# Broadcast of the softmax reciprocals moved from TensorE transposes and ScalarE copies to DMAs through a DRAM scratch tensor

A Trainium2 kernel in raw Bass, reviewed for correctness before it was run.

## The reference

~~~python
import numpy as np
import jax
import jax.numpy as jnp
def _softmax(x, axis=-1):
    return jax.nn.softmax(x, axis=axis)
def _gelu(x):
    return jax.nn.gelu(x, approximate=True)
def _silu(x):
    return jax.nn.silu(x)
def _sigmoid(x):
    return jax.nn.sigmoid(x)
def _layernorm(x, axis=-1, eps=1e-05):
    m = jnp.mean(x, axis=axis, keepdims=True)
    v = jnp.var(x, axis=axis, keepdims=True)
    return (x - m) / jnp.sqrt(v + eps)
def _scatter_add(tgt, idx, src, axis=0):
    return tgt.at[idx].add(src)
def _segment_sum(src, seg, n):
    return jax.ops.segment_sum(src, seg, n)
kernel_name = 'mk_conv_seq_d1_conv_nchw256_r2_2ba782'
def setup_inputs(seed: int=0):
    np.random.seed(seed)
    _w = jnp.asarray
    def _rec_inputs():
        import jax
        import jax.numpy as jnp
        _gk = jax.random.key(seed)
        x = -0.0002928 + 1 * jax.random.normal(jax.random.fold_in(_gk, 1), (4, 128, 32, 32), jnp.float32)
        return x
    x = _rec_inputs()
    def _L0_conv_setup():
        import jax, jax.numpy as jnp
        import numpy as np
        GN_GROUPS = 8
        GN_EPS = 1e-05
        def _group_norm(x, w, b):
            B, C, H, W = x.shape
            g = x.reshape(B, GN_GROUPS, C // GN_GROUPS, H * W)
            mean = g.mean(axis=(2, 3), keepdims=True)
            var = g.var(axis=(2, 3), keepdims=True)
            g = (g - mean) * jax.lax.rsqrt(var + GN_EPS)
            h = g.reshape(B, C, H * W)
            return h * w[None, :, None] + b[None, :, None]
        key = jax.random.key(seed)
        ks = jax.random.split(key, 11)
        B, C, H, W = (4, 128, 32, 32)
        s = 1.0 / np.sqrt(C)
        inp = {'x': jax.random.normal(ks[0], (B, C, H, W), dtype=jnp.float32), 'gn_w': jnp.ones((C,), jnp.float32), 'gn_b': jnp.zeros((C,), jnp.float32), 'qw': jax.random.normal(ks[1], (C, C), jnp.float32) * s, 'qb': jnp.zeros((C,), jnp.float32), 'kw': jax.random.normal(ks[2], (C, C), jnp.float32) * s, 'kb': jnp.zeros((C,), jnp.float32), 'vw': jax.random.normal(ks[3], (C, C), jnp.float32) * s, 'vb': jnp.zeros((C,), jnp.float32), 'pw': jax.random.normal(ks[4], (C, C), jnp.float32) * s, 'pb': jnp.zeros((C,), jnp.float32)}
        return inp
    _L0_conv_all = _L0_conv_setup()
    _L0_conv_in = {k: v for k, v in _L0_conv_all.items() if k in ('gn_w', 'gn_b', 'qw', 'qb', 'kw', 'kb', 'vw', 'vb', 'pw', 'pb')}
    del _L0_conv_all
    return {'x': x, 'L0_conv_gn_w': _L0_conv_in['gn_w'], 'L0_conv_gn_b': _L0_conv_in['gn_b'], 'L0_conv_qw': _L0_conv_in['qw'], 'L0_conv_qb': _L0_conv_in['qb'], 'L0_conv_kw': _L0_conv_in['kw'], 'L0_conv_kb': _L0_conv_in['kb'], 'L0_conv_vw': _L0_conv_in['vw'], 'L0_conv_vb': _L0_conv_in['vb'], 'L0_conv_pw': _L0_conv_in['pw'], 'L0_conv_pb': _L0_conv_in['pb']}
def reference(x, L0_conv_gn_w, L0_conv_gn_b, L0_conv_qw, L0_conv_qb, L0_conv_kw, L0_conv_kb, L0_conv_vw, L0_conv_vb, L0_conv_pw, L0_conv_pb):
    import jax
    import jax.numpy as jnp
    def _L0_conv_ref(x, gn_w, gn_b, qw, qb, kw, kb, vw, vb, pw, pb):
        import jax, jax.numpy as jnp
        import numpy as np
        GN_GROUPS = 8
        GN_EPS = 1e-05
        def _group_norm(x, w, b):
            B, C, H, W = x.shape
            g = x.reshape(B, GN_GROUPS, C // GN_GROUPS, H * W)
            mean = g.mean(axis=(2, 3), keepdims=True)
            var = g.var(axis=(2, 3), keepdims=True)
            g = (g - mean) * jax.lax.rsqrt(var + GN_EPS)
            h = g.reshape(B, C, H * W)
            return h * w[None, :, None] + b[None, :, None]
        B, C, H, W = x.shape
        h = _group_norm(x, gn_w, gn_b)
        q = jnp.einsum('oc,bcn->bon', qw, h) + qb[None, :, None]
        k = jnp.einsum('oc,bcn->bon', kw, h) + kb[None, :, None]
        v = jnp.einsum('oc,bcn->bon', vw, h) + vb[None, :, None]
        attn = jnp.einsum('bcn,bcm->bnm', q, k) / jnp.sqrt(jnp.asarray(C, x.dtype))
        attn = jax.nn.softmax(attn, axis=-1)
        out = jnp.einsum('bnm,bcm->bcn', attn, v)
        out = jnp.einsum('oc,bcn->bon', pw, out) + pb[None, :, None]
        return x + out.reshape(B, C, H, W)
    def _gn(v, G=32, eps=1e-05):
        B_, C_, H_, W_ = v.shape
        g = v.reshape(B_, G, C_ // G, H_, W_)
        m = jnp.mean(g, axis=(2, 3, 4), keepdims=True)
        s = jnp.var(g, axis=(2, 3, 4), keepdims=True)
        return ((g - m) / jnp.sqrt(s + eps)).reshape(v.shape)
    def _ln_c(v, eps=1e-06):
        m = jnp.mean(v, axis=1, keepdims=True)
        s = jnp.var(v, axis=1, keepdims=True)
        return (v - m) / jnp.sqrt(s + eps)
    def _ln_t(v, eps=1e-05):
        m = jnp.mean(v, axis=-1, keepdims=True)
        s = jnp.var(v, axis=-1, keepdims=True)
        return (v - m) / jnp.sqrt(s + eps)
    def _to_tokens(v):
        B_, C_, H_, W_ = v.shape
        return v.reshape(B_, C_, H_ * W_).transpose(0, 2, 1)
    def _from_tokens(t, like):
        B_, C_, H_, W_ = like.shape
        return t.transpose(0, 2, 1).reshape(B_, C_, H_, W_)
    x = _L0_conv_ref(x, L0_conv_gn_w, L0_conv_gn_b, L0_conv_qw, L0_conv_qb, L0_conv_kw, L0_conv_kb, L0_conv_vw, L0_conv_vb, L0_conv_pw, L0_conv_pb)
    return x
_drawn_inputs = setup_inputs
def setup_inputs(seed=0):
    import zlib
    import numpy as np
    out = dict(_drawn_inputs(seed))
    spreads = {'L0_conv_gn_w': (1.0, 0.2),
     'L0_conv_gn_b': (0.0, 0.1),
     'L0_conv_qb': (0.0, 0.734),
     'L0_conv_kb': (0.0, 0.8),
     'L0_conv_vb': (0.0, 0.1),
     'L0_conv_pb': (0.0, 0.1)}
    factors = {}
    for name, (base, spread) in spreads.items():
        noise = np.random.default_rng([zlib.crc32(name.encode()), seed]).standard_normal(out[name].shape)
        drawn = base * np.exp(spread * noise) if base else spread * noise
        out[name] = jnp.asarray(drawn.astype(out[name].dtype))
    for name, factor in factors.items():
        out[name] = (out[name] * factor).astype(out[name].dtype)
    return out
~~~

## The kernel before

This version passed the check below.

~~~python
from contextlib import ExitStack
import concourse.bass as bass
from concourse import mybir
from concourse.alu_op_type import AluOpType as ALU
F32 = mybir.dt.float32
F32R = mybir.dt.float32r
ACT = mybir.ActivationFunctionType
P = 128
Q = 32
NQ = P // Q
GROUPS = 8
EPS = 1e-5
BANK = 512
GC = 4
LAG = 7
VSPLIT = (3, 3, 2)
def build(nc, x, vectors, weights, out):
    B, C, N = x.shape
    CH = N // P
    KT = N // P
    CQ = GC * Q
    HALVES = N // BANK
    PT = KT // 2
    VP = len(VSPLIT)
    VFIRST = [sum(VSPLIT[:k]) for k in range(VP)]
    SCALE = float(C) ** -0.5
    CPG = C // GROUPS
    STEPS = B * CH
    L = B - 1
    NG = STEPS // GC
    MOVED_GROUPS = NG - 1
    DIRECT = GC * MOVED_GROUPS
    UNITS = GC * MOVED_GROUPS
    UW = 2 * CQ
    PN = 2 * P
    PW1 = P + 1
    assert B == 4 and C == P and HALVES == 2 and CH == 8 and KT == CH and sum(VSPLIT) == KT
    with ExitStack() as ctx:
        def sb(name, shape, dt=F32):
            return ctx.enter_context(nc.sbuf_tensor(name, shape, dt))
        def psum(name, shape):
            return ctx.enter_context(nc.psum_tensor(name, shape, F32))
        def sem(name):
            return ctx.enter_context(nc.semaphore(name))
        w_in = sb("w_in", [P, 4, P])
        QW, KW, PW, VW = range(4)
        cols = sb("cols", [P, 6])
        GNW, GNB, QB, KB, VB, PB = range(6)
        ident = sb("ident", [P, P])
        group_mean = sb("group_mean", [P, P])
        deviation = sb("deviation", [P, P])
        minus_half = sb("minus_half", [P, 1])
        warm = sb("warm", [P, 1])
        wa_hi = sb("wa_hi", [P, P], F32R)
        wa_lo = sb("wa_lo", [P, P], F32R)
        wpv = sb("wpv", [P, P + 3])
        g_bias = wpv[:, P + 1:P + 2]
        row_const = wpv[:, P + 2:P + 3]
        out_bias = sb("out_bias", [P, 1])
        bn = sb("bn", [P, HALVES, 6])
        chan = sb("chan", [P, 2])
        neg_mean = sb("neg_mean", [P, 1])
        cvar = sb("cvar", [P, 1])
        gvar = sb("gvar", [P, 1])
        rstd = sb("rstd", [P, 1])
        gscale = sb("gscale", [P, 1])
        gshift = sb("gshift", [P, 1])
        h = sb("h", [P, N])
        h_hi = sb("h_hi", [P, 2, N], F32R)
        h_lo = sb("h_lo", [P, 2, N], F32R)
        g_hi = sb("g_hi", [P, N], F32R)
        g_lo = sb("g_lo", [P, N], F32R)
        v = sb("v", [P, 3, KT, P])
        row_term = sb("row_term", [P, 2, CH])
        s_sb = sb("s_sb", [P, 3, N])
        rowmin = sb("rowmin", [P, CH])
        den = sb("den", [P, 2, GC])
        rden = sb("rden", [P, 2, GC])
        rden_bc = sb("rden_bc", [P, 2, BANK])
        xb = sb("xb", [P, B, N])
        pT = sb("pT", [P, 2, NQ, KT, CQ])
        blocks = [sb("blocks0", [P, NQ, KT, GC, Q]), sb("blocks1", [P, NQ, KT, GC, Q])]
        x_sb = sb("x_sb", [P, B, N])
        pair_T = sb("pair_T", [P, 2, KT, 2, P])
        S = psum("S", [P, 2, N])
        ACC = psum("ACC", [P, 2, BANK])
        A0 = psum("A0", [P, BANK])
        A1 = psum("A1", [P, BANK])
        pair_out = [ACC[:, 1, 0:PN], S[:, 1, 0:PN]]
        PROD_V, PROD_ROW, PROD_G, PROD_C, PROD_B = 0, P, P + 1, P + 2, P + 3
        product_a = S[:, 0, 0:P]
        x0_loaded = [sem(f"x0_loaded{f}") for f in range(HALVES)]
        x1_loaded, xs_loaded, w_loaded, cols_loaded = map(sem, ("x1_loaded", "xs_loaded", "w_loaded", "cols_loaded"))
        ident_ready, gm_ready, dev_ready, half_ready = map(sem, ("ident_ready", "gm_ready", "dev_ready", "half_ready"))
        prod_psum, wa_hi_ready, wa_lo_ready = map(sem, ("prod_psum", "wa_hi_ready", "wa_lo_ready"))
        wpv_ready, bias_ready = map(sem, ("wpv_ready", "bias_ready"))
        bn_ready, chan_ready, dmean_psum, neg_mean_ready = map(sem, ("bn_ready", "chan_ready", "dmean_psum", "neg_mean_ready"))
        cvar_ready, gvar_psum, gvar_ready, rstd_ready = map(sem, ("cvar_ready", "gvar_psum", "gvar_ready", "rstd_ready"))
        gscale_ready, gshift_ready = map(sem, ("gscale_ready", "gshift_ready"))
        h0_ready = [sem(f"h0_ready{f}") for f in range(HALVES)]
        h_ready, h_hi_ready, h0_lo_ready, h_lo_ready = map(sem, ("h_ready", "h_hi_ready", "h0_lo_ready", "h_lo_ready"))
        g0_hi_first, g0_lo_first = map(sem, ("g0_hi_first", "g0_lo_first"))
        g_psum, g_hi_ready, g_lo_ready = map(sem, ("g_psum", "g_hi_ready", "g_lo_ready"))
        v_psum, v_ready, row_ready = map(sem, ("v_psum", "v_ready", "row_ready"))
        xb_ready = sem("xb_ready")
        scores_psum, rowmin_ready, probs_ready, blocks_ready = map(sem, ("scores_psum", "rowmin_ready", "probs_ready", "blocks_ready"))
        moved = [[sem(f"moved{k}_{a}") for a in range(NQ)] for k in range(2)]
        MOVED = 16 * NQ
        part_done = sem("part_done")
        rden_ready, bc_psum, bc_ready = map(sem, ("rden_ready", "bc_psum", "bc_ready"))
        normed_ready, out_ready, stored = map(sem, ("normed_ready", "out_ready", "stored"))
        tp_psum, pair_done = map(sem, ("tp_psum", "pair_done"))
        pair_ready = [sem(f"pair_ready{f}") for f in range(HALVES)]
        pair_normed, pair_out_ready = map(sem, ("pair_normed", "pair_out_ready"))
        block = ctx.enter_context(nc.Block())
        @block.sync
        def _(sp):
            def move_group(g):
                sp.wait_ge(blocks_ready, GC * (g + 1))
                if g > 1:
                    sp.wait_ge(part_done, GC * (g - 1))
                for a in range(NQ):
                    for j in range(NQ):
                        sp.dma_start(pT[Q * j:Q * (j + 1), g % 2, a].rearrange("p t n -> p (t n)"),
                                     blocks[g % 2][Q * a:Q * (a + 1), j].rearrange("p t c q -> p (t c q)"))\
                          .then_inc(moved[g % 2][a], 16)
            def store_group(g):
                sp.wait_ge(out_ready, g + 1)
                b, f = g // 2, g % 2
                sp.dma_start(out[b, :, BANK * f:BANK * (f + 1)], xb[:, b, BANK * f:BANK * (f + 1)]).then_inc(stored, 16)
            for f in range(HALVES):
                cs = slice(BANK * f, BANK * (f + 1))
                sp.dma_start(x_sb[:, 0, cs], x[0, :, cs]).then_inc(x0_loaded[f], 16)
            sp.dma_start(x_sb[:, 1, :], x[1]).then_inc(x1_loaded, 16)
            sp.dma_start(x_sb[:, 2:B, :], x[2:B].rearrange("b c n -> c b n")).then_inc(xs_loaded, 16)
            for g in range(MOVED_GROUPS):
                move_group(g)
                if g > 2:
                    store_group(g - 3)
            for g in range(MOVED_GROUPS - 3, MOVED_GROUPS - 1):
                store_group(g)
            for r in range(2):
                sp.wait_ge(pair_out_ready, r + 1)
                cs = slice(BANK + PN * r, BANK + PN * (r + 1))
                sp.dma_start(out[L, :, cs], xb[:, L, cs]).then_inc(stored, 16)
                if r == 0:
                    store_group(MOVED_GROUPS - 1)
            sp.wait_ge(stored, 16 * (MOVED_GROUPS + 2))
        @block.tensor
        def _(pe):
            def group_deviations(b):
                pe.wait_ge(chan_ready, b + 1)
                if b > 1:
                    pe.wait_ge(bc_ready, 2 * b - 3)
                pe.matmul(A0[:, 0:1], deviation[:, :], chan[:, 0:1], start=True, stop=True).then_inc(dmean_psum, 1)
            def group_vars(b):
                pe.wait_ge(cvar_ready, b + 1)
                pe.wait_ge(neg_mean_ready, b + 1)
                pe.matmul(A0[:, 2:3], group_mean[:, :], cvar[:, :], start=True, stop=True).then_inc(gvar_psum, 1)
            def query_key_products():
                pe.wait_ge(w_loaded, 16)
                pe.wait_ge(cols_loaded, 16)
                pe.matmul(product_a, w_in[:, QW, :], w_in[:, KW, :], start=True, stop=True).then_inc(prod_psum, 1)
                pe.matmul(A1[:, PROD_G:PROD_G + 1], w_in[:, KW, :], cols[:, QB:QB + 1], start=True, stop=True)
                pe.matmul(A1[:, PROD_ROW:PROD_ROW + 1], w_in[:, QW, :], cols[:, KB:KB + 1], start=True, stop=True)
                pe.matmul(A1[:, PROD_C:PROD_C + 1], cols[:, QB:QB + 1].to_broadcast([P, P]), cols[:, KB:KB + 1], start=True, stop=True)
            def value_products():
                pe.matmul(A1[:, PROD_V:PROD_V + P], w_in[:, VW, :], w_in[:, PW, :], start=True, stop=True)
                pe.matmul(A1[:, PROD_B:PROD_B + 1], w_in[:, PW, :], cols[:, VB:VB + 1], start=True, stop=True).then_inc(prod_psum, 1)
            def keep_warm(n):
                for _ in range(n):
                    pe.matmul(S[:, 0, BANK:BANK + P], ident[:, :], ident[:, :], start=True, stop=True)
            def project_g(b, f):
                to = ACC[:, f, :] if b == 0 else A1[:, :]
                cs = slice(BANK * f, BANK * (f + 1))
                if b == 0:
                    pe.wait_ge(wa_hi_ready, 1)
                    pe.wait_ge(wa_lo_ready, 1)
                else:
                    pe.wait_ge(v_ready, VP * b if f == 0 else VP * b + 2)
                    pe.wait_ge(row_ready, VP * b if f == 0 else VP * b + 2)
                pe.wait_ge(h_hi_ready, HALVES * b + f + 1)
                pe.matmul(to, wa_hi[:, :], h_hi[:, b % 2, cs], start=True, stop=False)
                pe.matmul(to, wa_lo[:, :], h_hi[:, b % 2, cs], start=False, stop=False)
                if b == 0:
                    pe.wait_ge(h0_lo_ready, f + 1)
                else:
                    pe.wait_ge(h_lo_ready, b)
                pe.matmul(to, wa_hi[:, :], h_lo[:, b % 2, cs], start=False, stop=True).then_inc(g_psum, 1)
            def value_tiles(b, k):
                if b == 0 and k == 0:
                    pe.wait_ge(wpv_ready, 2)
                    pe.wait_ge(bias_ready, 1)
                    pe.wait_ge(h0_ready[0], 1)
                elif k == 0 or k == 2 and b > 0:
                    pe.wait_ge(h_ready, b)
                    pe.wait_ge(g_lo_ready, HALVES * b + 1 + k // 2)
                else:
                    if b == 0 and k == 1:
                        pe.wait_ge(h0_ready[1], 1)
                    pe.wait_ge(v_ready, VP * b + k)
                    pe.wait_ge(row_ready, VP * b + k)
                for u in range(VSPLIT[k]):
                    t = VFIRST[k] + u
                    last = pe.matmul(A1[:, PW1 * u:PW1 * (u + 1)], h[:, P * t:P * (t + 1)], wpv[:, 0:PW1], start=True, stop=True)
                last.then_inc(v_psum, 1)
            def scores(c):
                b, i = c // CH, c % CH
                if c == 0:
                    pe.wait_ge(g0_hi_first, 1)
                    pe.wait_ge(g0_lo_first, 1)
                    pe.wait_ge(wa_lo_ready, 1)
                    pe.wait_ge(h_hi_ready, HALVES)
                    pe.wait_ge(h0_lo_ready, HALVES)
                elif i == 0 or c == 1 or i == GC:
                    half = 2 if i == GC else 1
                    pe.wait_ge(g_hi_ready, HALVES * b + half)
                    pe.wait_ge(g_lo_ready, HALVES * b + half)
                if c > 1:
                    pe.wait_ge(rowmin_ready, c - 1)
                qs = slice(P * i, P * (i + 1))
                for f in range(HALVES):
                    ks = slice(BANK * f, BANK * (f + 1))
                    pe.matmul(S[:, c % 2, ks], g_hi[:, qs], h_hi[:, b % 2, ks], start=True, stop=False)
                    pe.matmul(S[:, c % 2, ks], g_hi[:, qs], h_lo[:, b % 2, ks], start=False, stop=False)
                for f in range(HALVES):
                    ks = slice(BANK * f, BANK * (f + 1))
                    last = pe.matmul(S[:, c % 2, ks], g_lo[:, qs], h_hi[:, b % 2, ks], start=False, stop=True)
                last.then_inc(scores_psum, 1)
            def broadcast_rden(g):
                pe.wait_ge(rden_ready, g + 1)
                if g < NG - 2:
                    if g > 0:
                        pe.wait_ge(bc_ready, g)
                    pe.wait_ge(gvar_ready, min(g // 2 + g % 2 + 2, B))
                    to = A0
                else:
                    pe.wait_ge(rowmin_ready, STEPS - 1)
                    to = S[:, 0, BANK * (g % 2):BANK * (g % 2 + 1)]
                for c in range(GC):
                    last = pe.transpose(to[:, P * c:P * (c + 1)], rden[:, g % 2, c:c + 1].to_broadcast([P, P]), ident[:, :])
                last.then_inc(bc_psum, 1)
            def value_part(m):
                g, u = m // GC, m % GC
                b, pair, half = g // 2, u // 2, u % 2
                if u == 0:
                    pe.wait_ge(v_ready, VP * (b + 1))
                    if g > 1:
                        pe.wait_ge(normed_ready, g - 1)
                    if g == 0:
                        pe.wait_ge(g_lo_ready, HALVES)
                if half == 0:
                    for a in (2 * pair, 2 * pair + 1):
                        pe.wait_ge(moved[g % 2][a], MOVED * (g // 2 + 1))
                to = ACC[:, g % 2, UW * pair:UW * (pair + 1)].rearrange("p (a n) -> p a n", a=2)
                for w in range(PT):
                    t = PT * half + w
                    last = pe.matmul(to, v[:, b % 3, t, :], pT[:, g % 2, 2 * pair:2 * pair + 2, t, :], start=(t == 0), stop=(t == KT - 1))
                last.then_inc(part_done, 1)
            def transpose_probs(c):
                pe.wait_ge(probs_ready, c + 1)
                for f in range(HALVES):
                    to = (A1, A0)[f]
                    if c == DIRECT and f == 0:
                        pe.wait_ge(v_ready, VP * B)
                        pe.wait_ge(row_ready, VP * B)
                    if c == DIRECT and f == 1:
                        pe.wait_ge(bc_ready, NG - 2)
                    if c > DIRECT:
                        pe.wait_ge(pair_ready[f], c - DIRECT)
                    for w in range(PT):
                        t = PT * f + w
                        last = pe.transpose(to[:, P * w:P * (w + 1)], s_sb[:, c % 3, P * t:P * (t + 1)], ident[:, :])
                    last.then_inc(tp_psum, 1)
            def value_pair(r):
                for f in range(HALVES):
                    pe.wait_ge(pair_ready[f], 2 * (r + 1))
                pe.wait_ge(normed_ready, MOVED_GROUPS - 1)
                to = pair_out[r]
                for t in range(KT):
                    last = pe.matmul(to, v[:, L % 3, t, :], pair_T[:, r, t].rearrange("p d q -> p (d q)"), start=(t == 0), stop=(t == KT - 1))
                last.then_inc(pair_done, 1)
            pe.wait_ge(ident_ready, 2)
            keep_warm(8)
            pe.wait_ge(dev_ready, 1)
            group_deviations(0)
            query_key_products()
            group_vars(0)
            value_products()
            keep_warm(6)
            project_g(0, 0)
            value_tiles(0, 0)
            for c in range(STEPS):
                b, i = c // CH, c % CH
                scores(c)
                if i == 0:
                    value_tiles(b, 1)
                    if b < L:
                        group_deviations(b + 1)
                if i == 1:
                    project_g(b, 1)
                    if b < L:
                        group_vars(b + 1)
                if i == 2:
                    value_tiles(b, 2)
                    if b > 0:
                        broadcast_rden(2 * b - 1)
                if i == 6 and b < L:
                    project_g(b + 1, 0)
                    broadcast_rden(2 * b)
                if i == 7 and b < L:
                    value_tiles(b + 1, 0)
                if c > DIRECT:
                    transpose_probs(c - 1)
                if LAG <= c < UNITS + LAG:
                    value_part(c - LAG)
            value_part(STEPS - LAG)
            transpose_probs(STEPS - 1)
            for m in range(STEPS - LAG + 1, UNITS):
                value_part(m)
            broadcast_rden(NG - 2)
            broadcast_rden(NG - 1)
            value_pair(0)
            value_pair(1)
        @block.scalar
        def _(act):
            def normalize_hi(b, f0, f1):
                act.wait_ge(gshift_ready, b + 1)
                if b > 1:
                    act.wait_ge(scores_psum, CH * (b - 1))
                cs = slice(BANK * f0, BANK * f1)
                act.activation(h_hi[:, b % 2, cs], x_sb[:, b, cs], ACT.Identity, bias=gshift[:, :], scale=gscale[:, :])\
                   .then_inc(h_hi_ready, f1 - f0)
            def normalize(b):
                act.wait_ge(v_psum, VP * b)
                act.activation(h[:, :], x_sb[:, b, :], ACT.Identity, bias=gshift[:, :], scale=gscale[:, :]).then_inc(h_ready, 1)
            def round_g(b, f):
                act.wait_ge(g_psum, HALVES * b + f + 1)
                if b > 0:
                    act.wait_ge(scores_psum, CH * (b - 1) + GC * (f + 1))
                if b == 0 and f == 0:
                    act.wait_ge(g0_lo_first, 1)
                    act.activation(g_hi[:, P:BANK], ACC[:, 0, P:BANK], ACT.Identity, bias=g_bias).then_inc(g_hi_ready, 1)
                    return
                frm = ACC[:, f, :] if b == 0 else A1[:, :]
                act.activation(g_hi[:, BANK * f:BANK * (f + 1)], frm, ACT.Identity, bias=g_bias).then_inc(g_hi_ready, 1)
            def round_first_g():
                act.wait_ge(g_psum, 1)
                act.wait_ge(wpv_ready, 1)
                act.activation(g_hi[:, 0:P], ACC[:, 0, 0:P], ACT.Identity, bias=g_bias).then_inc(g0_hi_first, 1)
            def copy_v(b, k):
                act.wait_ge(v_psum, VP * b + k + 1)
                if b > 2:
                    act.wait_ge(part_done, CH * (b - 2))
                n = VSPLIT[k]
                act.copy(v[:, b % 3, VFIRST[k]:VFIRST[k] + n, :],
                         A1[:, 0:PW1 * n].rearrange("p (t c) -> p t c", t=n)[:, :, 0:P]).then_inc(v_ready, 1)
            def exponentials(c):
                g, k = c // GC, c % GC
                act.wait_ge(rowmin_ready, c + 1)
                if g > 1 and k == 0:
                    act.wait_ge(rden_ready, g - 1)
                act.activation(s_sb[:, c % 3, :], s_sb[:, c % 3, :], ACT.Exp, bias=rowmin[:, c % CH:c % CH + 1], scale=-1.0,
                               accum_out=den[:, g % 2, k:k + 1]).then_inc(probs_ready, 1)
            def copy_rden(g):
                act.wait_ge(bc_psum, g + 1)
                if g > 1:
                    act.wait_ge(out_ready, g - 1)
                act.copy(rden_bc[:, g % 2, :], A0[:, :] if g < NG - 2 else S[:, 0, BANK * (g % 2):BANK * (g % 2 + 1)]).then_inc(bc_ready, 1)
            def copy_pair(c):
                r, d = (c - DIRECT) // 2, c % 2
                act.wait_ge(tp_psum, HALVES * (c - DIRECT) + 1)
                act.copy(pair_T[:, r, 0:PT, d, :], A1[:, :].rearrange("p (t q) -> p t q", t=PT)).then_inc(pair_ready[0], 1)
            act.dma_start(cols[:, :], vectors).then_inc(cols_loaded, 16)
            act.dma_start(w_in[:, :, :], weights.rearrange("n a b -> a n b")).then_inc(w_loaded, 16)
            act.wait_ge(half_ready, 1)
            act.activation(warm[:, :], minus_half[:, :], ACT.Exp)
            act.wait_ge(prod_psum, 1)
            act.mul(wa_hi[:, :], product_a, -SCALE).then_inc(wa_hi_ready, 1)
            act.wait_ge(prod_psum, 2)
            act.mul(wpv[:, P:P + 3], A1[:, PROD_ROW:PROD_ROW + 3], -SCALE).then_inc(wpv_ready, 1)
            act.copy(wpv[:, 0:P], A1[:, PROD_V:PROD_V + P]).then_inc(wpv_ready, 1)
            act.activation(out_bias[:, :], A1[:, PROD_B:PROD_B + 1], ACT.Identity, bias=cols[:, PB:PB + 1]).then_inc(bias_ready, 1)
            for f in range(HALVES):
                normalize_hi(0, f, f + 1)
            round_first_g()
            round_g(0, 0)
            copy_v(0, 0)
            for c in range(STEPS):
                b, i = c // CH, c % CH
                if i == 0:
                    copy_v(b, 1)
                if i == 1:
                    round_g(b, 1)
                if i == 2:
                    copy_v(b, 2)
                if i == 3 and b < L:
                    normalize_hi(b + 1, 0, HALVES)
                if i == 4 and b < L:
                    normalize(b + 1)
                if i == 5 and b > 0:
                    if b < L:
                        copy_rden(2 * b - 1)
                if i == 3 and b == L:
                    copy_rden(2 * b - 1)
                if i == 7 and b < L:
                    copy_rden(2 * b)
                if i == 6 and b < L:
                    round_g(b + 1, 0)
                if i == 7 and b < L:
                    copy_v(b + 1, 0)
                if c > DIRECT:
                    copy_pair(c - 1)
                exponentials(c)
            copy_pair(STEPS - 1)
            copy_rden(NG - 2)
            copy_rden(NG - 1)
        @block.vector
        def _(dve):
            def half_stats(b, f):
                if b == 0:
                    dve.wait_ge(x0_loaded[f], 16)
                else:
                    dve.wait_ge(x1_loaded if b == 1 else xs_loaded, 16)
                    dve.wait_ge(chan_ready, b)
                dve.bn_stats(bn[:, f, :], x_sb[:, b, BANK * f:BANK * (f + 1)]).then_inc(bn_ready, 1)
            def channel_stats(b):
                dve.wait_ge(bn_ready, HALVES * (b + 1))
                if b > 0:
                    dve.wait_ge(dmean_psum, b)
                    dve.wait_ge(cvar_ready, b)
                    dve.wait_ge(neg_mean_ready, b)
                dve.bn_aggr(chan[:, :], bn[:, :, :].rearrange("p a b -> p (a b)")).then_inc(chan_ready, 1)
            def channel_vars(b):
                dve.wait_ge(dmean_psum, b + 1)
                if b > 0:
                    dve.wait_ge(gvar_psum, b)
                    dve.wait_ge(gshift_ready, b)
                dve.scalar_tensor_tensor(cvar[:, :], A0[:, 0:1], A0[:, 0:1], chan[:, 1:2], ALU.mult, ALU.add).then_inc(cvar_ready, 1)
                dve.tensor_tensor(neg_mean[:, :], A0[:, 0:1], chan[:, 0:1], ALU.subtract).then_inc(neg_mean_ready, 1)
            def group_var(b):
                dve.wait_ge(gvar_psum, b + 1)
                if b > 0:
                    dve.wait_ge(rstd_ready, b)
                dve.tensor_scalar(gvar[:, :], A0[:, 2:3], EPS, None, ALU.add).then_inc(gvar_ready, 1)
            def shift(b):
                dve.wait_ge(gscale_ready, b + 1)
                dve.wait_ge(neg_mean_ready, b + 1)
                if b > 1:
                    dve.wait_ge(h_ready, b - 1)
                    dve.wait_ge(h_hi_ready, HALVES * b)
                if b == 1:
                    dve.wait_ge(h0_ready[1], 1)
                    dve.wait_ge(h_hi_ready, HALVES)
                dve.scalar_tensor_tensor(gshift[:, :], neg_mean[:, :], gscale[:, :], cols[:, GNB:GNB + 1], ALU.mult, ALU.add)\
                   .then_inc(gshift_ready, 1)
            def split_h0(f):
                dve.wait_ge(h0_ready[f], 1)
                dve.wait_ge(h_hi_ready, f + 1)
                cs = slice(BANK * f, BANK * (f + 1))
                dve.tensor_tensor(h_lo[:, 0, cs], h[:, cs], h_hi[:, 0, cs].bitcast(F32), ALU.subtract).then_inc(h0_lo_ready, 1)
            def split_g(b, f):
                dve.wait_ge(g_hi_ready, HALVES * b + f + 1)
                cs = slice(BANK * f, BANK * (f + 1))
                if b == 0 and f == 0:
                    dve.scalar_tensor_tensor(g_lo[:, P:BANK], ACC[:, 0, P:BANK], g_bias, g_hi[:, P:BANK].bitcast(F32), ALU.add, ALU.subtract)\
                       .then_inc(g_lo_ready, 1)
                    return
                frm = ACC[:, f, :] if b == 0 else A1[:, :]
                dve.scalar_tensor_tensor(g_lo[:, cs], frm, g_bias, g_hi[:, cs].bitcast(F32), ALU.add, ALU.subtract)\
                   .then_inc(g_lo_ready, 1)
            def split_first_g():
                dve.wait_ge(g0_hi_first, 1)
                dve.scalar_tensor_tensor(g_lo[:, 0:P], ACC[:, 0, 0:P], g_bias, g_hi[:, 0:P].bitcast(F32), ALU.add, ALU.subtract)\
                   .then_inc(g0_lo_first, 1)
            def row_terms(b, k):
                n, t0 = VSPLIT[k], VFIRST[k]
                tiles = A1[:, 0:PW1 * n].rearrange("p (t c) -> p t c", t=n)
                dve.wait_ge(v_ready, VP * b + k + 1)
                if b > 1:
                    dve.wait_ge(rowmin_ready, CH * (b - 1))
                dve.tensor_scalar(row_term[:, b % 2, t0:t0 + n], tiles[:, :, P], row_const, None, ALU.add).then_inc(row_ready, 1)
            def drain_scores(c):
                b, i = c // CH, c % CH
                dve.wait_ge(scores_psum, c + 1)
                if i in VFIRST:
                    dve.wait_ge(row_ready, VP * b + VFIRST.index(i) + 1)
                if c > 2:
                    if c - 3 < DIRECT:
                        dve.wait_ge(blocks_ready, c - 2)
                    else:
                        dve.wait_ge(tp_psum, HALVES * (c - 2 - DIRECT))
                dve.tensor_scalar(s_sb[:, c % 3, :], S[:, c % 2, :], row_term[:, b % 2, i:i + 1], None, ALU.add, ALU.min,
                                  accum_out=rowmin[:, i:i + 1]).then_inc(rowmin_ready, 1)
            def transpose_blocks(c):
                g, k = c // GC, c % GC
                dve.wait_ge(probs_ready, c + 1)
                if g > 1 and k == 0:
                    for a in range(NQ):
                        dve.wait_ge(moved[g % 2][a], MOVED * (g // 2))
                dve.transpose(blocks[g % 2][:, :, :, k, :].rearrange("p j t q -> p t j q"),
                              s_sb[:, c % 3, :].rearrange("p (t j q) -> p t j q", t=KT, j=NQ)).then_inc(blocks_ready, 1)
            def invert_denominators(g):
                dve.wait_ge(probs_ready, GC * (g + 1))
                if g > 1:
                    dve.wait_ge(bc_psum, g - 1)
                dve.reciprocal(rden[:, g % 2, :], den[:, g % 2, :]).then_inc(rden_ready, 1)
            def divide(g):
                dve.wait_ge(part_done, GC * (g + 1))
                dve.wait_ge(bc_ready, g + 1)
                by_rden = rden_bc[:, g % 2, :].rearrange("p (c a q) -> p a c q", c=GC, a=NQ)
                dve.tensor_tensor(by_rden, ACC[:, g % 2, :].rearrange("p (a c q) -> p a c q", a=NQ, c=GC), by_rden, ALU.mult)\
                   .then_inc(normed_ready, 1)
            def copy_pair(c):
                r, d = (c - DIRECT) // 2, c % 2
                dve.wait_ge(tp_psum, HALVES * (c - DIRECT) + 2)
                dve.tensor_copy(pair_T[:, r, PT:KT, d, :], A0[:, :].rearrange("p (t q) -> p t q", t=PT)).then_inc(pair_ready[1], 1)
            def finish_pair(r):
                dve.wait_ge(bc_ready, NG)
                dve.wait_ge(pair_done, r + 1)
                cs = slice(PN * r, PN * (r + 1))
                xs = xb[:, L, BANK + PN * r:BANK + PN * (r + 1)]
                dve.tensor_tensor(rden_bc[:, 1, cs], pair_out[r], rden_bc[:, 1, cs], ALU.mult).then_inc(pair_normed, 1)
                dve.wait_ge(pair_normed, r + 1)
                dve.tensor_tensor(xs, rden_bc[:, 1, cs], xs, ALU.add).then_inc(pair_out_ready, 1)
            dve.memset(minus_half[:, :], -0.5).then_inc(half_ready, 1)
            half_stats(0, 0)
            half_stats(0, 1)
            channel_stats(0)
            channel_vars(0)
            group_var(0)
            half_stats(1, 0)
            dve.wait_ge(wa_hi_ready, 1)
            dve.scalar_tensor_tensor(wa_lo[:, :], product_a, -SCALE, wa_hi[:, :].bitcast(F32), ALU.mult, ALU.subtract)\
               .then_inc(wa_lo_ready, 1)
            dve.wait_ge(cols_loaded, 16)
            shift(0)
            cs0 = slice(0, BANK)
            dve.wait_ge(gshift_ready, 1)
            dve.tensor_scalar(h[:, cs0], x_sb[:, 0, cs0], gscale[:, :], gshift[:, :], ALU.mult, ALU.add).then_inc(h0_ready[0], 1)
            split_h0(0)
            split_h0(1)
            dve.wait_ge(wpv_ready, 1)
            split_first_g()
            split_g(0, 0)
            row_terms(0, 0)
            half_stats(1, 1)
            channel_stats(1)
            for c in range(STEPS):
                b, i = c // CH, c % CH
                if i == 1 and b < L:
                    channel_vars(b + 1)
                if i == 2 and b < L:
                    group_var(b + 1)
                if i == 3 and b < L:
                    shift(b + 1)
                if c > LAG + GC - 1 and (c - LAG) % GC == 0:
                    divide((c - LAG) // GC - 1)
                drain_scores(c)
                if 0 < c <= DIRECT:
                    transpose_blocks(c - 1)
                if c % GC == 0 and c > 0:
                    invert_denominators(c // GC - 1)
                if i == 0:
                    row_terms(b, 1)
                if i == 1:
                    split_g(b, 1)
                if i == 2:
                    row_terms(b, 2)
                if i == 6 and b < L:
                    split_g(b + 1, 0)
                if i == 7 and b < L:
                    row_terms(b + 1, 0)
                if i == 7 and b < L - 1:
                    half_stats(b + 2, 0)
                    half_stats(b + 2, 1)
                    channel_stats(b + 2)
                if c > DIRECT:
                    copy_pair(c - 1)
            invert_denominators(NG - 1)
            copy_pair(STEPS - 1)
            divide(MOVED_GROUPS - 1)
            finish_pair(0)
            finish_pair(1)
        @block.gpsimd
        def _(pool):
            def group_scale(b):
                pool.wait_ge(gvar_ready, b + 1)
                if b == 1:
                    pool.wait_ge(h0_ready[0], 1)
                    pool.wait_ge(h_hi_ready, HALVES)
                if b > 1:
                    pool.wait_ge(h_ready, b - 1)
                    pool.wait_ge(h_hi_ready, HALVES * b)
                pool.tensor_tensor(rstd[:, :], gvar[:, :], minus_half[:, :], ALU.pow).then_inc(rstd_ready, 1)
                pool.wait_ge(rstd_ready, b + 1)
                pool.tensor_tensor(gscale[:, :], rstd[:, :], cols[:, GNW:GNW + 1], ALU.mult).then_inc(gscale_ready, 1)
            def split_h(b):
                pool.wait_ge(h_ready, b)
                pool.wait_ge(h_hi_ready, HALVES * (b + 1))
                if b > 1:
                    pool.wait_ge(scores_psum, CH * (b - 1))
                pool.tensor_tensor(h_lo[:, b % 2, :], h[:, :], h_hi[:, b % 2, :].bitcast(F32), ALU.subtract).then_inc(h_lo_ready, 1)
            def add_bias(b):
                if b == 0:
                    pool.wait_ge(bias_ready, 1)
                else:
                    pool.wait_ge(x1_loaded if b == 1 else xs_loaded, 16)
                pool.tensor_scalar(xb[:, b, :], x_sb[:, b, :], 1.0, out_bias[:, :], ALU.mult, ALU.add).then_inc(xb_ready, 1)
            def add_residual(g):
                b, f = g // 2, g % 2
                pool.wait_ge(normed_ready, g + 1)
                pool.wait_ge(xb_ready, b + 1)
                xs = xb[:, b, BANK * f:BANK * (f + 1)]
                pool.tensor_tensor(xs, rden_bc[:, g % 2, :], xs, ALU.add).then_inc(out_ready, 1)
            pool.memset(ident[:, :], 0.0).then_inc(ident_ready, 1)
            pool.wait_ge(ident_ready, 1)
            pool.affine_select(out=ident[:, :], in_=ident[:, :], compare_op=ALU.not_equal, fill=1.0, base=0,
                               pattern=[[-1, P]], channel_multiplier=1).then_inc(ident_ready, 1)
            gm = group_mean[:, :].rearrange("p (g c) -> p g c", g=GROUPS)
            pool.memset(group_mean[:, :], 1.0 / CPG).then_inc(gm_ready, 1)
            pool.wait_ge(gm_ready, 1)
            pool.affine_select(out=gm, in_=gm, compare_op=ALU.is_ge, fill=0.0, base=0,
                               pattern=[[-CPG, GROUPS], [0, CPG]], channel_multiplier=1).then_inc(gm_ready, 1)
            pool.wait_ge(gm_ready, 2)
            pool.affine_select(out=gm, in_=gm, compare_op=ALU.is_ge, fill=0.0, base=CPG - 1,
                               pattern=[[CPG, GROUPS], [0, CPG]], channel_multiplier=-1).then_inc(gm_ready, 1)
            pool.wait_ge(ident_ready, 2)
            pool.wait_ge(gm_ready, 3)
            pool.tensor_tensor(deviation[:, :], ident[:, :], group_mean[:, :], ALU.subtract).then_inc(dev_ready, 1)
            pool.wait_ge(half_ready, 1)
            pool.wait_ge(cols_loaded, 16)
            group_scale(0)
            pool.wait_ge(gshift_ready, 1)
            pool.tensor_scalar(h[:, BANK:N], x_sb[:, 0, BANK:N], gscale[:, :], gshift[:, :], ALU.mult, ALU.add)\
                .then_inc(h0_ready[1], 1)
            for c in range(STEPS):
                b, i = c // CH, c % CH
                if i == 2 and b < L:
                    group_scale(b + 1)
                if c == 0:
                    add_bias(0)
                    add_bias(1)
                if c == 3:
                    add_bias(2)
                    add_bias(3)
                if i == 4 and b < L:
                    split_h(b + 1)
                if c > LAG + GC - 1 and (c - LAG) % GC == 0:
                    add_residual((c - LAG) // GC - 1)
            add_residual(MOVED_GROUPS - 1)
def kernel(x, L0_conv_gn_w, L0_conv_gn_b, L0_conv_qw, L0_conv_qb, L0_conv_kw, L0_conv_kb,
           L0_conv_vw, L0_conv_vb, L0_conv_pw, L0_conv_pb):
    import numpy as np
    import concourse.bacc as bacc
    from concourse.bass_utils import run_bass_kernel_spmd
    B, C, H, W = x.shape
    given = {
        "x": np.asarray(x).reshape(B, C, H * W),
        "vectors": np.stack([L0_conv_gn_w, L0_conv_gn_b, L0_conv_qb, L0_conv_kb, L0_conv_vb, L0_conv_pb], axis=1),
        "weights": np.stack([L0_conv_qw, L0_conv_kw, np.transpose(L0_conv_pw), L0_conv_vw]),
    }
    arrays = {name: np.ascontiguousarray(a) for name, a in given.items()}
    nc = bacc.Bacc("TRN2", target_bir_lowering=False, num_devices=1)
    ins = {n: nc.dram_tensor(n, a.shape, mybir.dt.from_np(a.dtype), kind="ExternalInput").ap()
           for n, a in arrays.items()}
    out = nc.dram_tensor("out", arrays["x"].shape, F32, kind="ExternalOutput").ap()
    build(nc, **ins, out=out)
    got = run_bass_kernel_spmd(nc, [arrays], core_ids=[0])
    return got.results[0]["out"].reshape(B, C, H, W)
~~~

## The change

The reciprocal softmax denominators of each group of four query chunks must appear as one 512-wide row on all 128 partitions. The earlier version made that row with four TensorE transposes and a ScalarE copy out of PSUM. This version has the sync queue write `rden` as a row of the DRAM tensor `rden_rows`, then read that row back into `rden_bc` with a partition broadcast. This takes work off TensorE and ScalarE and frees `A0` and `S` from the broadcast.

~~~diff
--- before.py
+++ after.py
@@ -81,8 +81,9 @@
         pT = sb("pT", [P, 2, NQ, KT, CQ])
         blocks = [sb("blocks0", [P, NQ, KT, GC, Q]), sb("blocks1", [P, NQ, KT, GC, Q])]
         x_sb = sb("x_sb", [P, B, N])
         pair_T = sb("pair_T", [P, 2, KT, 2, P])
+        rden_rows = nc.dram_tensor("rden_rows", [NG, BANK], F32, kind="Internal").ap()
         S = psum("S", [P, 2, N])
         ACC = psum("ACC", [P, 2, BANK])
         A0 = psum("A0", [P, BANK])
         A1 = psum("A1", [P, BANK])
@@ -106,9 +107,10 @@
         scores_psum, rowmin_ready, probs_ready, blocks_ready = map(sem, ("scores_psum", "rowmin_ready", "probs_ready", "blocks_ready"))
         moved = [[sem(f"moved{k}_{a}") for a in range(NQ)] for k in range(2)]
         MOVED = 16 * NQ
         part_done = sem("part_done")
-        rden_ready, bc_psum, bc_ready = map(sem, ("rden_ready", "bc_psum", "bc_ready"))
+        rden_ready, bc_ready = map(sem, ("rden_ready", "bc_ready"))
+        rden_in_rows = sem("rden_in_rows")
         normed_ready, out_ready, stored = map(sem, ("normed_ready", "out_ready", "stored"))
         tp_psum, pair_done = map(sem, ("tp_psum", "pair_done"))
         pair_ready = [sem(f"pair_ready{f}") for f in range(HALVES)]
         pair_normed, pair_out_ready = map(sem, ("pair_normed", "pair_out_ready"))
@@ -123,8 +125,15 @@
                     for j in range(NQ):
                         sp.dma_start(pT[Q * j:Q * (j + 1), g % 2, a].rearrange("p t n -> p (t n)"),
                                      blocks[g % 2][Q * a:Q * (a + 1), j].rearrange("p t c q -> p (t c q)"))\
                           .then_inc(moved[g % 2][a], 16)
+            def spread_rden(g):
+                sp.wait_ge(rden_ready, g + 1)
+                sp.dma_start(rden_rows[g:g + 1, :].rearrange("o (c q) -> q (o c)", c=GC), rden[:, g % 2, :]).then_inc(rden_in_rows, 16)
+                sp.wait_ge(rden_in_rows, 16 * (g + 1))
+                if g > 1:
+                    sp.wait_ge(out_ready, g - 1)
+                sp.dma_start(rden_bc[:, g % 2, :], rden_rows[g:g + 1, :].to_broadcast([P, BANK])).then_inc(bc_ready, 16)
             def store_group(g):
                 sp.wait_ge(out_ready, g + 1)
                 b, f = g // 2, g % 2
                 sp.dma_start(out[b, :, BANK * f:BANK * (f + 1)], xb[:, b, BANK * f:BANK * (f + 1)]).then_inc(stored, 16)
@@ -136,8 +145,10 @@
             for g in range(MOVED_GROUPS):
                 move_group(g)
                 if g > 2:
                     store_group(g - 3)
+                spread_rden(g)
+            spread_rden(NG - 1)
             for g in range(MOVED_GROUPS - 3, MOVED_GROUPS - 1):
                 store_group(g)
             for r in range(2):
                 sp.wait_ge(pair_out_ready, r + 1)
@@ -149,10 +160,10 @@
         @block.tensor
         def _(pe):
             def group_deviations(b):
                 pe.wait_ge(chan_ready, b + 1)
-                if b > 1:
-                    pe.wait_ge(bc_ready, 2 * b - 3)
+                if b > 0:
+                    pe.wait_ge(gvar_ready, b)
                 pe.matmul(A0[:, 0:1], deviation[:, :], chan[:, 0:1], start=True, stop=True).then_inc(dmean_psum, 1)
             def group_vars(b):
                 pe.wait_ge(cvar_ready, b + 1)
                 pe.wait_ge(neg_mean_ready, b + 1)
@@ -226,21 +237,8 @@
                 for f in range(HALVES):
                     ks = slice(BANK * f, BANK * (f + 1))
                     last = pe.matmul(S[:, c % 2, ks], g_lo[:, qs], h_hi[:, b % 2, ks], start=False, stop=True)
                 last.then_inc(scores_psum, 1)
-            def broadcast_rden(g):
-                pe.wait_ge(rden_ready, g + 1)
-                if g < NG - 2:
-                    if g > 0:
-                        pe.wait_ge(bc_ready, g)
-                    pe.wait_ge(gvar_ready, min(g // 2 + g % 2 + 2, B))
-                    to = A0
-                else:
-                    pe.wait_ge(rowmin_ready, STEPS - 1)
-                    to = S[:, 0, BANK * (g % 2):BANK * (g % 2 + 1)]
-                for c in range(GC):
-                    last = pe.transpose(to[:, P * c:P * (c + 1)], rden[:, g % 2, c:c + 1].to_broadcast([P, P]), ident[:, :])
-                last.then_inc(bc_psum, 1)
             def value_part(m):
                 g, u = m // GC, m % GC
                 b, pair, half = g // 2, u // 2, u % 2
                 if u == 0:
@@ -264,9 +262,9 @@
                     if c == DIRECT and f == 0:
                         pe.wait_ge(v_ready, VP * B)
                         pe.wait_ge(row_ready, VP * B)
                     if c == DIRECT and f == 1:
-                        pe.wait_ge(bc_ready, NG - 2)
+                        pe.wait_ge(gvar_ready, B)
                     if c > DIRECT:
                         pe.wait_ge(pair_ready[f], c - DIRECT)
                     for w in range(PT):
                         t = PT * f + w
@@ -302,13 +300,10 @@
                     if b < L:
                         group_vars(b + 1)
                 if i == 2:
                     value_tiles(b, 2)
-                    if b > 0:
-                        broadcast_rden(2 * b - 1)
                 if i == 6 and b < L:
                     project_g(b + 1, 0)
-                    broadcast_rden(2 * b)
                 if i == 7 and b < L:
                     value_tiles(b + 1, 0)
                 if c > DIRECT:
                     transpose_probs(c - 1)
@@ -317,10 +312,8 @@
             value_part(STEPS - LAG)
             transpose_probs(STEPS - 1)
             for m in range(STEPS - LAG + 1, UNITS):
                 value_part(m)
-            broadcast_rden(NG - 2)
-            broadcast_rden(NG - 1)
             value_pair(0)
             value_pair(1)
         @block.scalar
         def _(act):
@@ -361,13 +354,8 @@
                 if g > 1 and k == 0:
                     act.wait_ge(rden_ready, g - 1)
                 act.activation(s_sb[:, c % 3, :], s_sb[:, c % 3, :], ACT.Exp, bias=rowmin[:, c % CH:c % CH + 1], scale=-1.0,
                                accum_out=den[:, g % 2, k:k + 1]).then_inc(probs_ready, 1)
-            def copy_rden(g):
-                act.wait_ge(bc_psum, g + 1)
-                if g > 1:
-                    act.wait_ge(out_ready, g - 1)
-                act.copy(rden_bc[:, g % 2, :], A0[:, :] if g < NG - 2 else S[:, 0, BANK * (g % 2):BANK * (g % 2 + 1)]).then_inc(bc_ready, 1)
             def copy_pair(c):
                 r, d = (c - DIRECT) // 2, c % 2
                 act.wait_ge(tp_psum, HALVES * (c - DIRECT) + 1)
                 act.copy(pair_T[:, r, 0:PT, d, :], A1[:, :].rearrange("p (t q) -> p t q", t=PT)).then_inc(pair_ready[0], 1)
@@ -397,25 +385,16 @@
                 if i == 3 and b < L:
                     normalize_hi(b + 1, 0, HALVES)
                 if i == 4 and b < L:
                     normalize(b + 1)
-                if i == 5 and b > 0:
-                    if b < L:
-                        copy_rden(2 * b - 1)
-                if i == 3 and b == L:
-                    copy_rden(2 * b - 1)
-                if i == 7 and b < L:
-                    copy_rden(2 * b)
                 if i == 6 and b < L:
                     round_g(b + 1, 0)
                 if i == 7 and b < L:
                     copy_v(b + 1, 0)
                 if c > DIRECT:
                     copy_pair(c - 1)
                 exponentials(c)
             copy_pair(STEPS - 1)
-            copy_rden(NG - 2)
-            copy_rden(NG - 1)
         @block.vector
         def _(dve):
             def half_stats(b, f):
                 if b == 0:
@@ -502,22 +481,22 @@
                               s_sb[:, c % 3, :].rearrange("p (t j q) -> p t j q", t=KT, j=NQ)).then_inc(blocks_ready, 1)
             def invert_denominators(g):
                 dve.wait_ge(probs_ready, GC * (g + 1))
                 if g > 1:
-                    dve.wait_ge(bc_psum, g - 1)
+                    dve.wait_ge(rden_in_rows, 16 * (g - 1))
                 dve.reciprocal(rden[:, g % 2, :], den[:, g % 2, :]).then_inc(rden_ready, 1)
             def divide(g):
                 dve.wait_ge(part_done, GC * (g + 1))
-                dve.wait_ge(bc_ready, g + 1)
+                dve.wait_ge(bc_ready, 16 * (g + 1))
                 by_rden = rden_bc[:, g % 2, :].rearrange("p (c a q) -> p a c q", c=GC, a=NQ)
                 dve.tensor_tensor(by_rden, ACC[:, g % 2, :].rearrange("p (a c q) -> p a c q", a=NQ, c=GC), by_rden, ALU.mult)\
                    .then_inc(normed_ready, 1)
             def copy_pair(c):
                 r, d = (c - DIRECT) // 2, c % 2
                 dve.wait_ge(tp_psum, HALVES * (c - DIRECT) + 2)
                 dve.tensor_copy(pair_T[:, r, PT:KT, d, :], A0[:, :].rearrange("p (t q) -> p t q", t=PT)).then_inc(pair_ready[1], 1)
             def finish_pair(r):
-                dve.wait_ge(bc_ready, NG)
+                dve.wait_ge(bc_ready, 16 * NG)
                 dve.wait_ge(pair_done, r + 1)
                 cs = slice(PN * r, PN * (r + 1))
                 xs = xb[:, L, BANK + PN * r:BANK + PN * (r + 1)]
                 dve.tensor_tensor(rden_bc[:, 1, cs], pair_out[r], rden_bc[:, 1, cs], ALU.mult).then_inc(pair_normed, 1)
~~~

## The check

The check is the build for the chip, then a run in the instruction-level simulator with its race detector on. The run must end, and the outputs must be finite and agree with the reference within bounds. The ways it can end:

A. it passes
B. a data race: two accesses to the same memory (SBUF, PSUM or DRAM) that nothing orders, a PSUM bank conflict among them
C. a semaphore race: a wait that different increments can meet, or an increment or clear that is not ordered with a wait and can change what the wait sees
D. deadlock or hang: instructions wait on each other for ever, whether the build finds the cycle, the simulator stops, or the run times out
E. NaN or inf turns up in an output or on the way
F. wrong values: finite, but they differ from the reference by more than the check allows
G. a read of memory that was never written or still holds another tile's data, or an access out of bounds
H. the build refuses the kernel: no space, an operand or instruction that the hardware rules do not allow, or a check of the builder such as low-precision accumulation
I. the chip stops the program with an error

## The review, before the run

Constants: STEPS = 32, GC = 4, NG = 8, MOVED_GROUPS = 7, DIRECT = 28, LAG = 7.

**Layout.** `"o (c q) -> q (o c)"` puts `rden[q, c]` at column 128c + q. `divide` reads `(c a q)`, the same order the transposes gave. Both sides of the first DMA are [128, 4], and the read-back is [128, 512] with a repeated source, which is allowed. Each group has its own row, written before it is read. Safe.

**DRAM write then read.** `sp.wait_ge(rden_in_rows, 16 * (g + 1))` stands between the two DMAs. It also keeps the `rden_in_rows` increments serial, because row DMA g+1 is issued only after row DMA g has landed. The DVE wait `rden_in_rows, 16 * (g - 1)` is therefore unambiguous and protects reuse of `rden[:, g % 2]`. Safe.

**Reuse of `rden_bc`.** DMA g waits for `out_ready >= g - 1`, so `add_residual(g - 2)` has finished with that half. DMA 7 waits for 6, which covers group 5. Safe.

**A0.** `group_deviations(b)` now waits for `gvar_ready >= b`. That means `group_var(b-1)` has read column 2, and `group_vars(b-1)` had already waited for `cvar_ready` and `neg_mean_ready`. The transposes into A0 at c = 28 wait for `gvar_ready >= 4`, its last reader. Safe.

**S and ACC at the tail.** `value_pair(1)` writes S[:, 1] after TensorE has seen `probs_ready >= 32`, which implies `rowmin_ready >= 32`. `value_pair(0)` writes ACC[:, 1] after `normed_ready >= 6`. Safe.

**Deadlock.** `spread_rden(g)` needs `rden_ready` g+1 (DVE step 4g+4) and `out_ready` g-1 (`divide(g-2)` at step 4g+3). The next `move_group` needs blocks from step 4g+8. Group 7's reciprocal comes after the DVE loop, and its wait for 96 on `rden_in_rows` needs only row DMA 5. The stores total 9, matching `16 * (MOVED_GROUPS + 2)`. No cycle found.

**`bc_ready`: the least trusted place.** It used to be incremented by an in-order engine. Now eight DMAs add 16 each to one semaphore, and SP never waits for it. The only waits are in `divide` (16(g+1)) and `finish_pair` (128).

For groups 0 and 1:
- Broadcast DMA 0 is issued after `rden_ready >= 1`, which is DVE step 4.
- Broadcast DMA 1 is issued after `rden_ready >= 2`, which is step 8. It has no `out_ready` wait, since g > 1 is false.
- `divide(0)` runs at step 11 and waits for 16.

Nothing makes DMA 0 land before DMA 1 starts, and nothing holds DMA 1 until `divide(0)` has passed. The 16 may come from DMA 1, or from a mixture of the two.

The gap persists for later groups. DMA g+1 waits for `out_ready >= g`, which reaches back only to `divide(g-1)` and its wait for 16g. That proves broadcasts 0 to g-1, not g. At the end, DMA 7 follows `divide(5)` and its wait for 96, so DMA 6 is still unproved while `divide(6)` waits for 112. Only the wait for 128 counts every increment.

The Trainium skill's DMA page states that DMAs from one issuing engine do not complete in FIFO order, and that two in flight on one semaphore can satisfy a wait meant for the first. The code elsewhere avoids this: `moved` is split by parity and by `a`, and `x0_loaded` by half. `bc_ready` has no such split. Time usually separates the two DMAs, but a detector judges ordering.

**Second doubt.** The row DMA's DRAM side has a last dimension of step 128, so it moves 4-byte elements, 512 of them. This is slow. A builder check on non-contiguous DMAs could refuse it, and no earlier DMA in the kernel has this form.

Numerics are unchanged: the reciprocals are copied as float32.

Chances: A 15%, B 8%, C 53%, D 3%, E 1%, F 2%, G 1%, H 16%, I 1%.

Forecast: C

## The result

The version was refused by the build.

~~~text
ValueError: Your last dimension for rden_rows ap.ap=[[1, 128], [128, 4]] isn't contiguous! This results in O(n) DMAs for 1 element each. Fix or silence with `dma_start(..., allow_slow_non_contiguous=True)` or `with nc.allow_non_contiguous_dma(reason=...)`, which add [1, 1] padding
  line 647, in kernel: build(nc, **ins, out=out)
  line 118, in build: @block.sync
  line 149, in _: spread_rden(g)
  line 131, in spread_rden: sp.dma_start(rden_rows[g:g + 1, :].rearrange("o (c q) -> q (o c)", c=GC), rden[:, g % 2, :]).then_inc(rden_in_rows, 16)
~~~

## The repair

A later version passed the same check. Against the failing version:

~~~diff
--- before.py
+++ after.py
@@ -128,7 +128,8 @@
                           .then_inc(moved[g % 2][a], 16)
             def spread_rden(g):
                 sp.wait_ge(rden_ready, g + 1)
-                sp.dma_start(rden_rows[g:g + 1, :].rearrange("o (c q) -> q (o c)", c=GC), rden[:, g % 2, :]).then_inc(rden_in_rows, 16)
+                sp.dma_start(rden_rows[g:g + 1, :].rearrange("o (c q) -> q (o c)", c=GC), rden[:, g % 2, :],
+                             allow_slow_non_contiguous=True).then_inc(rden_in_rows, 16)
                 sp.wait_ge(rden_in_rows, 16 * (g + 1))
                 if g > 1:
                     sp.wait_ge(out_ready, g - 1)
~~~

## Why

**The fault.** The refused statement is the first DMA in `spread_rden`, whose destination is `rden_rows[g:g + 1, :].rearrange("o (c q) -> q (o c)", c=GC)`.

- One row of `rden_rows` is BANK = 512 consecutive float32 values. With GC = 4 it splits into c = 4 and q = 128.
- In that row, q steps by 1 element and c steps by 128.
- The rearrange puts q first and `(o c)` last. The destination pattern is therefore 128 entries of step 1, then 4 entries of step 128, which is the `ap.ap=[[1, 128], [128, 4]]` of the message.

The last dimension has step 128, so neighbouring elements of the innermost run are 512 bytes apart. Each of the 128 × 4 = 512 elements becomes a transfer of 4 bytes. In this kernel the builder refuses that form unless the caller asks for it.

The source `rden[:, g % 2, :]` is not the complaint: its last dimension is 4 consecutive elements. The read-back into `rden_bc` has a last dimension of 512 consecutive elements on both sides.

**Order of events.** The error is raised while the kernel is built. The trace runs through the loop's `spread_rden(g)`. The pattern has the same shape for every g, so the first trip, g = 0, already fails, after `move_group(0)` has been emitted. Neither the simulator nor its race detector ran on this version.

**The repair.** Its one change is `allow_slow_non_contiguous=True` on that DMA, one of the two ways the message offers. By the message it adds a `[1, 1]` padding dimension, so the last dimension the builder sees is a single element. The addresses and the number of small transfers stay the same. The flag therefore silences a cost check; it does not make the transfer contiguous. Values were never at issue: the scattered write places `rden[q, c]` at column 128c + q as intended, and the repaired version passed the whole check.

**What the repair says about the review's main suspicion.** The repaired version leaves `bc_ready` untouched, with eight broadcasts adding 16 each to it. It passed, so the check did not object to that sharing.

A reason can be worked out from the code. Between broadcast g and broadcast g+1, SP issues row DMA g+1 on the same queue and waits for `rden_in_rows` to reach 16(g+2). Both kinds of DMA have 128 as the slowest dimension on each side. By the Trainium skill's DMA page, such a DMA runs on all 16 engines. The page also says that each engine's semaphore increment lands only after every earlier write of that engine. If so, the full count of row DMA g+1 shows that broadcast g has landed before broadcast g+1 is issued.

The evidence does not settle whether the simulator accepts the kernel for this reason. It also does not show how much slower the 512 small writes make the kernel.

## On a chip

The builder objects to cost, not to wrong data: the DMA page says a non-contiguous last dimension lowers to one descriptor per element. Spread over 16 engines that is 32 data elements each, far below that page's limit of 65,535 descriptors per engine, so slowness is the harm that the text supports for this form. No chip run is shown.

## The review in hindsight

The review named the cause and chose another letter. Its "Second doubt" says that the row DMA's DRAM side "has a last dimension of step 128, so it moves 4-byte elements, 512 of them", and that a builder check "could refuse it". It also noticed that no earlier DMA in the kernel has this form. It still gave H 16% and C 53%. A refusal by the builder comes before any race detector, so this doubt should have been weighed first.

The step that carried the forecast was "Nothing makes DMA 0 land before DMA 1 starts". That was not checked against the lines between the two broadcasts. Row DMA 1 and `sp.wait_ge(rden_in_rows, 16 * (g + 1))` stand there on the same queue. The review had used that wait to order each row write before its read-back and the row writes among themselves, but had not applied it to the broadcasts. It quoted the rule that DMAs do not complete in FIFO order, but not the strongly ordered increment on the same page, nor the count of engines for these shapes. The repaired version kept `bc_ready` as it was and passed, so the predicted failure did not occur in this check.

## What to carry to other kernels

When a change adds a DMA with a rearranged side, write out its [step, count] pairs first: a last dimension whose step is not 1 can be refused by the builder, as here, unless the code explicitly allows it. Settle what the build can refuse before weighing races, because the build comes first. Before calling two DMAs on one semaphore unordered, look for another DMA and a wait on it between them on the same queue, and count the engines that each one uses. That is something to check, not a guarantee: the DMA page advises one semaphore per in-flight slot.
